# A change to a kernel

A Trainium2 kernel in raw Bass. Each change is traced through the code before it is run; then its result is given, and at the end why.

## The kernel

This version passes the check below. Parts that the changes do not touch are left out, as marked.

~~~python
from contextlib import ExitStack
import concourse.bass as bass
from concourse import mybir
F32 = mybir.dt.float32
BF16 = mybir.dt.bfloat16
I32 = mybir.dt.int32
ALU = mybir.AluOpType
ACT = mybir.ActivationFunctionType
AX_X = mybir.AxisListType.X
P = 128
N = 3125
E = 50000
D = 256
K2 = D // P
TILES = -(-E // P)
BLOCKS = -(-N // P)
NODES = BLOCKS * P
RING = 8
UNROLL = 2 * RING
STEPS = -(-(TILES + BLOCKS - 1) // UNROLL) * UNROLL
SPAD = 512
CHUNKS = SPAD // P
assert TILES <= SPAD and STEPS <= SPAD
NCOL = 400
NGROUP = NODES // NCOL
TRS = 5
ROW = D + 1
EPS = 1e-5
RESET = -2e38
LOW = -1e30
SM_EPS = 1e-9
LAYERS = 3
FAR = 1e6
FUNCS = {"Relu": ACT.Relu, "Copy": ACT.Copy, "Sqrt": ACT.Sqrt, "Identity": ACT.Identity,
         "Sigmoid": ACT.Sigmoid, "Tanh": ACT.Tanh}
REL2, REL8 = 2, 8
GROUPS = [
# ... lines 38 to 44 left out
BIASES = ["bp1", "bm1", "bm2", "bm3", "ln2_g", "ln2_b", "ln3_g", "ln3_b", "b_in", "bp_0", "bp_1", "bp_2",
# ... lines 46 to 77 left out
def ln(src, centred, squares):
    return [("dense", "mean", [src], "M", "Copy", None), ("centre", src, centred, squares),
            ("dense", "mean", [squares], "M", "Sqrt", None), ("recip",)]
def gnn_kernel(nc, edges, xT, weights, biases, out, table, table_rel, table_typ, spill, resets):
    PLAN = plan()
    FIRST = {kind: [n for n, s in enumerate(PLAN) if s[0] == kind][0] for kind in {s[0] for s in PLAN}}
    with ExitStack() as ctx:
        def sb(name, shape, dt=F32):
            return ctx.enter_context(nc.sbuf_tensor(name, shape, dt))
        def sem(name):
            return ctx.enter_context(nc.semaphore(name))
        X = sb("X", [P, K2, NODES])
        H = sb("H", [P, K2, NODES])
        B = sb("B", [P, K2, NODES])
        C = sb("C", [P, K2, NODES])
        AM = sb("AM", [P, BLOCKS * ROW + NODES])
        A = AM[:, 0:BLOCKS * ROW].rearrange("p (b r) -> p b r", r=ROW)
        M = AM[:, BLOCKS * ROW:].rearrange("p (o n) -> p o n", o=1)
        G = AM[:, 0:BLOCKS * 3 * D // 2].bitcast(BF16).rearrange("p (b s d) -> p b s d", s=3, d=D)
        BIG = {"X": X, "H": H, "B": B, "C": C, "M": M}
        def window(h, c):
            return C[:, c, h * 4 * P:(h + 1) * 4 * P]
        W = sb("W", [P, max(sum(k * m for _, k, m in g) for g in GROUPS)])
        Wfold = sb("Wfold", [P, 2, K2, D])
        bias = sb("bias", [P, len(BIASES), K2])
        ring = sb("ring", [P, RING, ROW])
        work = sb("work", [P, 2 * TRS * D])
        stage_in = work[:, 0:TRS * D].rearrange("p (k d) -> p k d", d=D)
        stage_out = work[:, TRS * D:].rearrange("p (k d) -> p k d", d=D)
        ohot = work[:, 0:RING * P].rearrange("p (k e) -> p k e", e=P)
        ohot_bf = work[:, 0:RING * P // 2].bitcast(BF16).rearrange("p (k e) -> p k e", e=P)
        back = work[:, 1024:1536].rearrange("p (k d) -> p k d", d=D)
        junk = work[:, 1536:1792]
        resetw = work[:, 1792:2304].bitcast(BF16).rearrange("p (h e) -> p h e", h=2)
        ohT = work[:, 2304:2432].bitcast(BF16).rearrange("p (k e) -> p k e", e=P)
        ident = sb("ident", [P, P])
        identb = sb("identb", [P, P], BF16)
        ones = sb("ones", [P, P])
        meanw = sb("meanw", [P, K2, P])
        epsc = sb("epsc", [P, 1])
# ... lines 118 to 133 left out
        sm_a = stage_in[:, 0:2, :].rearrange("p a d -> p (a d)").rearrange("p (c e) -> p c e", e=P)
        sm_b = stage_in[:, 2:4, :].rearrange("p a d -> p (a d)").rearrange("p (c e) -> p c e", e=P)
        sm_c = stage_out[:, 0:2, :].rearrange("p a d -> p (a d)").rearrange("p (c e) -> p c e", e=P)
        PS = ctx.enter_context(nc.psum_tensor("PS", [P, 8, 512], F32))
        PSB = PS[:].rearrange("p b e -> p (b e)").bitcast(BF16).rearrange("p (b e) -> p b e", b=8)
        flatB = B[:].rearrange("p c n -> p (c n)")
        flatC = C[:].rearrange("p c n -> p (c n)")
        flatH = H[:].rearrange("p c n -> p (c n)")
        edge_int = flatB[:, 0:6 * SPAD].bitcast(I32).rearrange("p (a c e) -> p a c e", a=6, e=P)
        scratch = flatB[:, 6 * SPAD:7 * SPAD]
        counts = flatB[:, 7 * SPAD:7 * SPAD + 32]
        small = flatB[:, 7 * SPAD + 32:7 * SPAD + 224].rearrange("p (j b) -> p j b", b=32)
        bound = flatB[:, 7 * SPAD + 224:7 * SPAD + 224 + BLOCKS + 1]
        ge2 = flatB[:, 7 * SPAD + 256:7 * SPAD + 256 + BLOCKS]
# ... lines 148 to 151 left out
        diag = flatH[:, 0:2 * SPAD].rearrange("p (a s) -> p a s", a=2)
        row128 = flatH[:, 2 * SPAD:3 * SPAD]
        pick = flatH[:, 3 * SPAD:7 * SPAD].rearrange("p (c s) -> p c s", c=CHUNKS)
        reset_flat = flatH[:, 7 * SPAD:7 * SPAD + SPAD // 2].bitcast(BF16)
        reset_bf = reset_flat.rearrange("p (c e) -> p c e", e=P)
        def flat_of(rows):
            return (rows if isinstance(rows, bass.AP) else rows[:]).rearrange("p c e -> p (c e)")
        def wide(k):
            base, at = (flatB, k) if k < 3 else (flatC, k - 3)
            return base[:, at * REL8 * D:(at + 1) * REL8 * D]
        wview = {}
        for g in GROUPS:
            at = 0
# ... lines 165 to 170 left out
        def bias_of(name, c):
            return bias[:, BIASES.index(name), c:c + 1]
        stage_done = sem("stage_done")
# ... lines 174 to 190 left out
        slot_free = sem("slot_free")
        spilled = [sem(f"spilled{k}") for k in range(RING)]
        passed = sem("passed")
# ... lines 194 to 198 left out
        oh_made = sem("oh_made")
        oh_tr = sem("oh_tr")
        oht_in = sem("oht_in")
        expanded = sem("expanded")
        summed = sem("summed")
        added = sem("added")
        moved = sem("moved")
        stored = sem("stored")
        block = ctx.enter_context(nc.Block())
        def before(n, kinds):
            return sum(1 for s in PLAN[:n] if s[0] in kinds)
        def groups_before(n):
            return (sum(NGROUP * halves_out(s) for s in PLAN[:n] if s[0] == "dense")
                    + 4 * BLOCKS * before(n, ("table8",)))
        def halves_out(s):
            return 1 if s[1] in ("mean", "W1", "W2") else 2
        TR = ("table", "untranspose", "split")
        TR8 = TR + ("table8",)
        EDGE = ("maxpool", "score", "attend", "sum")
        GATHERS = ("maxpool", "score", "sum")
        SUMS = ("maxpool", "attend", "sum")
        split_step = sem("split_step")
        def pe_hands(n):
            return 4 * before(n, ("steps",)) + before(n, ("fold",)) + 6 * before(n, ("softmax",))
        def dve_hands(n):
            return 4 * before(n, ("steps",)) + 5 * before(n, ("softmax",))
        def one(rows, at):
            return rows[bass.ds(at, 1)].rearrange("o p d -> (o p) d")
        def begin(eng, n):
            if n:
                eng.wait_ge(stage_done, n)
        def block_regs(eng, s, count=4):
            regs = nc.values_load_multi_w_load_instructions(
                blk[0:1, bass.ds(s, count)], engines=(eng.engine,), min_val=0, max_val=BLOCKS - 1,
                skip_runtime_bounds_check_because="the table is cut to the last block")[1]
            return regs
        @block.gpsimd
        def _(pool):
# ... lines 237 to 240 left out
            pool.memset(carry[:], LOW)
            pool.memset(ident[:], 0.0).then_inc(consts, 1)
            pool.iota(iota_row[:], pattern=[[1, P]], base=0, channel_multiplier=0,
                      allow_small_or_imprecise_dtypes=True)
            pool.iota(tail[:], pattern=[[P, CHUNKS]], base=0, channel_multiplier=1,
                      allow_small_or_imprecise_dtypes=True)
            pool.wait_ge(consts, 1)
            pool.affine_select(out=ident[:], in_=ident[:], compare_op=ALU.not_equal, fill=1.0, base=0,
                               pattern=[[-1, P]], channel_multiplier=1).then_inc(consts, 1)
            pool.wait_ge(consts, 2)
            pool.tensor_copy(identb[:], ident[:]).then_inc(consts, 1)
            for n, s in enumerate(PLAN):
                if s[0] not in ("maxpool", "score", "sum"):
                    continue
                begin(pool, n)
                gathers = before(n, ("maxpool", "score", "sum")) * STEPS
                uses = before(n, EDGE) * STEPS
                spills = 1 + before(n, ("score",)) * (STEPS // RING)
                src = {"rel": table_rel, "typ": table_typ}.get(s[-1], table)
                ids = idx[s[-1]] if s[0] == "sum" else idx["src"]
                with pool.Fori(0, STEPS // UNROLL) as i:
                    for h in range(2):
                        pool.wait_ge(slot_free, i * UNROLL + (uses + h * RING + 1))
                        pool.tensor_copy(idx_now[:, h, :], ids[:, bass.ds(i * UNROLL + h * RING, RING)]).then_inc(staged, 1)
                        pool.wait_ge(staged, i * 2 + (gathers // RING + h + 1))
                        for k in range(RING):
                            pool.wait_ge(slot_free, i * UNROLL + (uses + h * RING + k + 1))
                            if s[0] == "score":
                                pool.wait_ge(spilled[k], i * 32 + 16 * (spills + h))
                            pool.sem_inc(passed, 1)
                            pool.indirect_dma_start(
                                ring[:, k, 0:D], None, src,
                                bass.IndirectOffsetOnAxis(ap=idx_now[:, h, k:k + 1], axis=0)).then_inc(gathered[k], 16)
        @block.sync
        def _(sp):
# ... lines 276 to 357 left out
        def _(act):
            for n, s in enumerate(PLAN):
                if s[0] == "dense":
# ... lines 361 to 364 left out
                    with act.Fori(0, NGROUP // 2) as i:
                        for j in range(2 * halves):
# ... lines 367 to 377 left out
                            nc.scalar.activation(dst[:, j % halves, cols], PS[:, bank, 0:NCOL], fn, **more).then_inc(mm_out, 1)
                    act.wait_ge(mm_out, g0 + NGROUP * halves + 4)
                    act.sem_inc(stage_done, 1)
                elif s[0] in TR:
                    begin(act, n)
                    u = before(n, TR8) * BLOCKS
                    with act.Fori(0, BLOCKS // TRS) as i:
                        for k in range(TRS):
                            act.wait_ge(tr_done, i * TRS + (u + k + 1))
                            dst = stage_in[:, k, :]
                            if s[0] == "untranspose":
                                src = A[:, bass.ds(i * TRS + k, 1), 0:D].rearrange("p o d -> p (o d)")
                                if s[1]:
                                    nc.scalar.activation(dst, src, ACT.Copy, scale=rcol[:, bass.ds(i * TRS + k, 1)]).then_inc(tr_in, 1)
                                else:
                                    nc.scalar.activation(dst, src, ACT.Copy).then_inc(tr_in, 1)
                            else:
                                src = BIG[s[1]][:, :, bass.ds(i * (TRS * P) + k * P, P)]
                                nc.scalar.activation(dst.rearrange("p (c e) -> p c e", c=K2), src, ACT.Copy).then_inc(tr_in, 1)
                elif s[0] == "centre":
                    h0 = 2 * before(n, ("centre",))
                    for c in range(K2):
                        act.wait_ge(half_ready, h0 + c + 1)
                        last = nc.scalar.activation(BIG[s[3]][:, c, :], BIG[s[2]][:, c, :], ACT.Square)
                    last.then_inc(stage_done, 1)
                elif s[0] == "tanh":
                    begin(act, n)
                    nc.scalar.activation(BIG[s[1]][:], BIG[s[1]][:], ACT.Tanh).then_inc(stage_done, 1)
                elif s[0] == "table8":
                    g0 = groups_before(n)
                    with act.Fori(0, BLOCKS // TRS) as i:
                        for k in range(TRS):
                            act.wait_ge(tabled[k], i * 16 + 16 * (1 + before(n, ("table",)) * (BLOCKS // TRS)))
                            for q in range(4):
                                act.wait_ge(mm_done, i * (4 * TRS) + (g0 + 4 * k + q + 1))
                                nc.scalar.activation(wide(k)[:, q * 512:(q + 1) * 512], PS[:, (4 * k + q) % 8, :],
                                                     ACT.Copy).then_inc(mm_out, 1)
                elif s[0] == "fold":
                    act.wait_ge(from_pe, pe_hands(n) + 1)
                    for f in range(2):
                        for c in range(K2):
                            last = nc.scalar.activation(Wfold[:, f, c, :], PS[:, 2 * f + c, 0:D], ACT.Copy)
                    last.then_inc(stage_done, 1)
                elif s[0] == "maxpool":
                    m = before(n, ("maxpool",)) * STEPS
                    with act.Fori(0, STEPS // RING) as i:
                        for k in range(RING):
                            act.wait_ge(back_tr, i * RING + (m + k + 1 + 8))
                            act.wait_ge(summed, i * RING + (m + k + 1 - 2 + RING))
                            nc.scalar.activation(back[:, k % 2, :], PS[:, 4 + k % 2, 0:D], ACT.Copy).then_inc(back_in, 1)
                elif s[0] == "score":
                    q = before(n, ("score",)) * STEPS
                    with act.Fori(0, STEPS // RING) as i:
                        for k in range(RING):
                            act.wait_ge(oh_tr, i * RING + (q + k + 1 + RING))
                            act.wait_ge(expanded, i * RING + (q + k + 1))
                            nc.scalar.activation(ohT[:, k % 2, :], PSB[:, k % 2, 0:P], ACT.Copy).then_inc(oht_in, 1)
                elif s[0] == "softmax":
                    act.wait_ge(arg_ready, before(n, ("softmax",)) + 1)
                    nc.scalar.activation(sm_a, sm_c, ACT.Exp).then_inc(exp_done, 1)
        @block.tensor
        def _(pe):
            pe.wait_ge(consts, 3)
            for n, s in enumerate(PLAN):
# ... lines 442 to 535 left out
                elif s[0] == "maxpool":
                    begin(pe, n)
                    u = before(n, EDGE) * STEPS
                    g0 = before(n, GATHERS) * (STEPS // RING)
                    oh0 = before(n, EDGE) * (STEPS // 4)
                    m = before(n, ("maxpool",)) * STEPS
                    a0 = before(n, SUMS) * STEPS
                    def to_features(i, h):
                        pe.wait_ge(win_max, i * 2 + (m // 4 + h + 1))
                        for k4 in range(4):
                            k = 4 * h + k4
                            pe.wait_ge(gathered[k], i * 16 + 16 * (g0 + 1))
                            for c in range(K2):
                                last = nc.tensor.transpose(PS[:, 2 * h + c, k4 * P:(k4 + 1) * P],
                                                           ring[:, k, c * P:(c + 1) * P], ident[:])
                            last.then_inc(slot_free, 1)
                    def to_edges(i, k):
                        pe.wait_ge(back_in, i * RING + (m + k + 1))
                        for c in range(K2):
                            last = nc.tensor.transpose(PS[:, 4 + k % 2, c * P:(c + 1) * P],
                                                       window(k // 4, c)[:, (k % 4) * P:(k % 4 + 1) * P], ident[:])
                        last.then_inc(back_tr, 1)
                    def to_nodes(i, k):
                        pe.wait_ge(back_in, i * RING + (m + k + 1 + 2))
                        pe.wait_ge(added, i * RING + (a0 + k + 1))
                        nc.tensor.matmul(PS[:, 6 + k % 2, 0:D], ohot[:, k, :], back[:, k % 2, :],
                                         start=True, stop=True).then_inc(summed, 1)
                    def body(i, final):
                        for h in range(2):
                            if h == 0:
                                to_features(i, 1)
                            elif not final:
                                to_features(i + 1, 0)
                            pe.wait_ge(win_max, i * 2 + (m // 4 + h + 1 + 2))
                            pe.wait_ge(oh_made, i * 2 + (oh0 + h + 1))
                            to_edges(i, 4 * h)
                            for k in range(4 * h, 4 * h + 4):
                                if k % 4 < 3:
                                    to_edges(i, k + 1)
                                to_nodes(i, k)
# ... lines 576 to 579 left out
                elif s[0] == "score":
# ... lines 581 to 584 left out
                    def turn(i, k):
                        if k % 4 == 0:
                            pe.wait_ge(oh_made, i * 2 + (oh0 + k // 4 + 1))
                        pe.wait_ge(oht_in, i * RING + (q + k + 1))
                        nc.tensor.transpose(PSB[:, k % 2, 0:P], ohot_bf[:, k, :], identb[:]).then_inc(oh_tr, 1)
                    def body(i, final):
                        for k in range(RING):
                            if k % 4 == 0:
                                blocks = block_regs(pe, i * RING + k)
                            if k < RING - 1:
                                turn(i, k + 1)
                            elif not final:
                                turn(i + 1, 0)
                            pe.wait_ge(oht_in, i * RING + (q + k + 1 + 2))
                            pe.wait_ge(slot_free, i * RING + (u + k + 1 + 4))
                            for part in range(3):
                                rows = G[:, bass.ds(blocks[k % 4], 1), part, :].rearrange("p o d -> p (o d)")
                                last = nc.tensor.matmul(PS[:, 2 + k % 4, 0:D], ohT[:, k % 2, :], rhs=rows,
                                                        start=(part == 0), stop=(part == 2))
                            last.then_inc(expanded, 1)
                    turn(0, 0)
                    with pe.Fori(0, STEPS // RING - 1) as i:
                        body(i, False)
                    body(STEPS // RING - 1, True)
                elif s[0] in ("sum", "attend"):
                    begin(pe, n)
                    landed = reloaded if s[0] == "attend" else gathered
                    g0 = before(n, ("attend",) if s[0] == "attend" else GATHERS) * (STEPS // RING)
                    oh0 = before(n, EDGE) * (STEPS // 4)
                    a0 = before(n, SUMS) * STEPS
                    with pe.Fori(0, STEPS // RING) as i:
                        for k in range(RING):
                            if k % 4 == 0:
                                pe.wait_ge(oh_made, i * 2 + (oh0 + k // 4 + 1))
                            pe.wait_ge(landed[k], i * 16 + 16 * (g0 + 1))
                            pe.wait_ge(added, i * RING + (a0 + k + 1 - 4 + 2))
                            nc.tensor.matmul(PS[:, k % 4, 0:ROW], ohot[:, k, :], ring[:, k, :],
                                             start=True, stop=True).then_inc(slot_free, 1)
        @block.vector
        def _(dve):
            done = [0]
            def link(ins):
                done[0] += 1
                ins.then_inc(vec, 1)
                dve.wait_ge(vec, done[0])
            V = nc.vector
            V.memset(ring[:, :, D:ROW], 1.0).then_inc(slot_free, RING)
            V.memset(rcol[:], 0.0).then_inc(mm_out, 4)
            for s_, c_ in ((tr_done, TRS), (tr_out, TRS), (win_max, 2), (back_tr, 8), (back_in, 2), (oh_tr, RING),
                           (oht_in, 2), (expanded, 2), (summed, RING), (added, 2), (moved, 1)):
                dve.sem_inc(s_, c_)
            def one_hots(i, h, loc, scale=None, bf=False):
                if scale is None:
                    to = (ohot_bf if bf else ohot)[:, 4 * h:4 * h + 4, :]
                    at = loc[:, bass.ds(i * RING + 4 * h, 4)].rearrange("p (k o) -> p k o", o=1).to_broadcast([P, 4, P])
                    row = iota_row[:].rearrange("p (o e) -> p o e", o=1).to_broadcast([P, 4, P])
                    V.tensor_tensor(to, row, at, ALU.is_equal).then_inc(oh_made, 1)
                else:
                    for k in range(4 * h, 4 * h + 4):
                        last = V.tensor_scalar(ohot[:, k, :], iota_row[:], loc[:, bass.ds(i * RING + k, 1)],
                                               scale[:, bass.ds(i * RING + k, 1)], ALU.is_equal, ALU.mult)
                    last.then_inc(oh_made, 1)
            for n, s in enumerate(PLAN):
# ... lines 648 to 719 left out
                elif s[0] == "centre":
                    begin(dve, n)
                    for c in range(K2):
                        V.tensor_tensor(BIG[s[2]][:, c, :], BIG[s[1]][:, c, :], M[:, 0, :], ALU.subtract).then_inc(half_ready, 1)
                elif s[0] == "recip":
                    begin(dve, n)
                    V.reciprocal(M[:, 0, :], M[:, 0, :]).then_inc(stage_done, 1)
                elif s[0] == "relu_mul":
                    begin(dve, n)
                    for c in range(K2):
                        last = V.scalar_tensor_tensor(BIG[s[1]][:, c, :], BIG[s[2]][:, c, :], 0.0, M[:, 0, :], ALU.max, ALU.mult)
                    last.then_inc(stage_done, 1)
                elif s[0] == "affine":
                    begin(dve, n)
# ... lines 734 to 736 left out
                    link(last)
                    for c in range(K2):
                        last = V.tensor_scalar(x[:, c, :], x[:, c, :], bias_of(s[3], c), None, ALU.add)
                    last.then_inc(stage_done, 1)
                elif s[0] in ("add", "mul"):
                    begin(dve, n)
                    V.tensor_tensor(BIG[s[1]][:], BIG[s[1]][:], BIG[s[2]][:], ALU.add if s[0] == "add" else ALU.mult)\
                     .then_inc(stage_done, 1)
                elif s[0] == "add_relu":
                    begin(dve, n)
                    link(V.tensor_tensor(BIG[s[1]][:], BIG[s[1]][:], BIG[s[2]][:], ALU.add))
                    V.tensor_scalar(BIG[s[1]][:], BIG[s[1]][:], 0.0, None, ALU.max).then_inc(stage_done, 1)
                elif s[0] in TR:
                    u = before(n, TR8) * BLOCKS
                    v = before(n, TR) * BLOCKS
                    t = before(n, ("table",)) * (BLOCKS // TRS)
                    with dve.Fori(0, BLOCKS // TRS) as i:
                        for k in range(TRS):
# ... lines 755 to 759 left out
                            elif s[0] == "untranspose":
                                V.tensor_copy(BIG[s[2]][:, :, bass.ds(i * (TRS * P) + k * P, P)],
                                              PS[:, k, 0:D].rearrange("p (c e) -> p c e", c=K2)).then_inc(tr_out, 1)
                            else:
                                parts = [G[:, bass.ds(i * TRS + k, 1), a, :].rearrange("p o d -> p (o d)") for a in range(3)]
                                rest = stage_out[:, k, :]
                                b0 = before(n, ("split",)) * 4 * BLOCKS
                                for a in range(2):
                                    V.tensor_copy(parts[a], PS[:, k, 0:D] if a == 0 else rest).then_inc(split_step, 1)
                                    dve.wait_ge(split_step, i * (4 * TRS) + (b0 + 4 * k + 2 * a + 1))
                                    V.tensor_tensor(rest, PS[:, k, 0:D] if a == 0 else rest, parts[a], ALU.subtract)\
# ... lines 771 to 776 left out
                elif s[0] == "table8":
                    begin(dve, n)
                    u = before(n, TR8) * BLOCKS
                    with dve.Fori(0, BLOCKS // TRS) as i:
                        for k in range(TRS):
                            dve.wait_ge(tr_done, i * TRS + (u + k + 1))
                            V.tensor_copy(stage_in[:, k, :].rearrange("p (c e) -> p c e", c=K2),
                                          H[:, :, bass.ds(i * (TRS * P) + k * P, P)]).then_inc(tr_in, 1)
                elif s[0] == "maxpool":
                    begin(dve, n)
                    u = before(n, EDGE) * STEPS
                    m = before(n, ("maxpool",)) * STEPS
                    a0 = before(n, SUMS) * STEPS
                    link(V.memset(A, 0.0))
                    def scans(i, h):
                        dve.wait_ge(win_max, i * 2 + (m // 4 + h + 2))
                        dve.wait_ge(back_tr, i * RING + (m + 4 * h + 4))
                        dve.wait_ge(slot_free, i * RING + (u + 4 * h + 4 + RING))
                        dve.wait_ge(reset_in[h], i * 16 + 16 * (m // RING + 1))
                        for c in range(K2):
                            last = V.tensor_tensor_scan(window(h, c), resetw[:, h, :], PS[:, 2 * h + c, :],
                                                        window(1 - h, c)[:, 4 * P - 1:4 * P], ALU.add, ALU.max)
                        last.then_inc(win_max, 1)
                        one_hots(i, h, eloc)
                    def body(i, final):
                        for h in range(2):
                            if h == 0:
                                scans(i, 1)
                            elif not final:
                                scans(i + 1, 0)
                            blocks = block_regs(dve, i * RING + 4 * h)
                            for k in range(4 * h, 4 * h + 4):
                                dve.wait_ge(summed, i * RING + (m + k + 1 + RING))
                                dve.wait_ge(added, i * RING + (a0 + k + 2))
                                to = A[:, bass.ds(blocks[k % 4], 1), 0:D].rearrange("p o d -> p (o d)")
                                V.tensor_tensor(to, to, PS[:, 6 + k % 2, 0:D], ALU.add).then_inc(added, 1)
                    scans(0, 0)
                    with dve.Fori(0, STEPS // RING - 1) as i:
                        body(i, False)
                    body(STEPS // RING - 1, True)
                    dve.wait_ge(added, a0 + STEPS + 2)
                    dve.sem_inc(stage_done, 1)
                elif s[0] == "score":
# ... lines 820 to 823 left out
                    def body(i, final):
                        dve.wait_ge(moved, i + (q // RING + 1))
                        for h in range(2):
                            for k in range(4 * h, 4 * h + 4):
                                dve.wait_ge(expanded, i * RING + (q + k + 1 + 2))
                                dve.wait_ge(gathered[k], i * 16 + 16 * (g0 + 1))
                                dve.wait_ge(slot_free, i * RING + (u + k + RING))
                                V.tensor_tensor_reduce(junk, PS[:, 2 + k % 4, 0:D], ring[:, k, 0:D], 1.0, 0.0,
                                                       ALU.mult, ALU.add, score8[:, k:k + 1]).then_inc(slot_free, 1)
                            if not final:
                                one_hots(i + 1, h, dloc, bf=True)
                        dve.wait_ge(slot_free, i * RING + (u + RING + RING))
                        V.tensor_copy(score[:, bass.ds(i * RING, RING)], score8[:]).then_inc(moved, 1)
                    for h in range(2):
                        one_hots(0, h, dloc, bf=True)
                    with dve.Fori(0, STEPS // RING - 1) as i:
                        body(i, False)
                    body(STEPS // RING - 1, True)
                elif s[0] in ("sum", "attend"):
                    begin(dve, n)
                    u = before(n, EDGE) * STEPS
                    a0 = before(n, SUMS) * STEPS
                    link(V.memset(A, 0.0))
                    scale = score if s[0] == "attend" else None
                    def body(i, final):
                        for h in range(2):
                            blocks = block_regs(dve, i * RING + 4 * h)
                            for k in range(4 * h, 4 * h + 4):
                                dve.wait_ge(slot_free, i * RING + (u + k + 1 + RING))
                                dve.wait_ge(added, i * RING + (a0 + k + 2))
                                to = A[:, bass.ds(blocks[k % 4], 1), :].rearrange("p o d -> p (o d)")
                                V.tensor_tensor(to, to, PS[:, k % 4, 0:ROW], ALU.add).then_inc(added, 1)
                            if not final:
                                one_hots(i + 1, h, dloc, scale)
                    for h in range(2):
                        one_hots(0, h, dloc, scale)
                    with dve.Fori(0, STEPS // RING - 1) as i:
                        body(i, False)
                    body(STEPS // RING - 1, True)
                    dve.wait_ge(added, a0 + STEPS + 2)
                    total = A[:, :, D:ROW].rearrange("p b o -> p (b o)")
                    if s[0] == "attend":
                        link(V.tensor_scalar(rcol[:], total, SM_EPS, None, ALU.add))
                    else:
                        link(V.tensor_scalar(rcol[:], total, 1.0, None, ALU.max))
                    V.reciprocal(rcol[:], rcol[:]).then_inc(stage_done, 1)
                elif s[0] == "softmax":
                    f0 = pe_hands(n)
# ... lines 872 to 878 left out
                    dve.wait_ge(from_pe, f0 + 2)
                    V.tensor_tensor_scan(carry[0:1, 1:SPAD + 1], rowhas[0:1, 0, :], PS[0:1, 1, :], LOW, ALU.add, ALU.max).then_inc(to_pe, 1)
                    dve.wait_ge(from_pe, f0 + 3)
                    link(V.tensor_copy(carry_col[:], PS[:, 2, 0:CHUNKS]))
# ... lines 883 to 903 left out
def edge_rows(src, dst, type2, type8):
    import numpy as np
    pad = SPAD * P - E
    d = np.concatenate([np.full(1, -1, np.int32), dst, np.full(pad + 1, 9999, np.int32)])
    zero = np.zeros(pad, np.int32)
    rest = [np.concatenate([a, zero]) for a in (src, type2, type8)]
    return np.stack([d[1:-1], d[:-2], d[2:], *rest])
def kernel(**inputs):
# ... lines 912 to 915 left out
    def halves(w):
        return w.reshape(w.shape[0] // P, P, w.shape[1]).transpose(1, 0, 2)
    def group(ws):
        return np.concatenate([halves(w).reshape(P, -1) for w in ws], axis=1)
# ... lines 920 to 943 left out
    def put(name, v):
        arrays[name] = np.ascontiguousarray(v)
        return nc.dram_tensor(name, v.shape, mybir.dt.from_np(v.dtype), kind="ExternalInput").ap()
    e = put("edges", edge_rows(a["src"], a["dst"], a["edge_type_2"], a["edge_type_8"]))
    args = [e, put("xT", xT), [put(f"w{i}", v) for i, v in enumerate(w)], put("bias_in", bias)]
    args.append(nc.dram_tensor("outT", (P, K2, N), F32, kind="ExternalOutput").ap())
    for name, shape, dt in (("table", (NODES, D), F32), ("table_rel", (REL2 * NODES, D), F32),
                            ("table_typ", (REL8 * NODES, D), F32), ("spill", (STEPS, P, D), F32), ("resets", (SPAD, P), BF16)):
        args.append(nc.dram_tensor(name, shape, dt, kind="Internal").ap())
# ... lines 953 to 957 left out
~~~

## The check

Each version is built for the chip and then run in the instruction-level simulator with its race detector on. The run must end, and the outputs must be finite and agree with the reference within bounds. A version can fail by a data race, a semaphore race, a deadlock, NaN or inf, wrong values, a read of memory that it has not written, or a refusal by the build. The simulator fills memory that was never written with NaN and refuses most reads of bytes that still belong to an earlier tile. The race detector takes semaphore waits and drains, with what follows from them, as order. Queue order serves between TensorE's matmuls and transposes, except in the row-tile case below; on another engine it does not order a compute instruction's write after an earlier compute instruction's read, whatever the distance. It also counts as data races, when nothing orders them, two engines on one PSUM bank and 32-partition quadrant, reads included; two matmuls from different row tiles of one tiling mode into one bank and quadrant; and two Pool instructions in which different Q7 cores both read or both write the same 16 partitions, the cores being counted from each operand's start partition. A wait on an engine's compute instruction covers its earlier compute instructions. Most reads of SBUF or PSUM bytes last written under another tensor's name are refused, padding included.

## Change 1, to the kernel above

~~~diff
--- before.py
+++ after.py
@@ -87,11 +87,13 @@
         def sem(name):
             return ctx.enter_context(nc.semaphore(name))
         X = sb("X", [P, K2, NODES])
-        H = sb("H", [P, K2, NODES])
+        HC = sb("HC", [P, 2 * K2 * NODES])
+        H = HC[:, 0:K2 * NODES].rearrange("p (c n) -> p c n", c=K2)
+        C = HC[:, K2 * NODES:].rearrange("p (c n) -> p c n", c=K2)
         B = sb("B", [P, K2, NODES])
-        C = sb("C", [P, K2, NODES])
         AM = sb("AM", [P, BLOCKS * ROW + NODES])
         A = AM[:, 0:BLOCKS * ROW].rearrange("p (b r) -> p b r", r=ROW)
+        A2 = HC[:, 2 * K2 * NODES - BLOCKS * ROW:].rearrange("p (b r) -> p b r", r=ROW)
         M = AM[:, BLOCKS * ROW:].rearrange("p (o n) -> p o n", o=1)
         G = AM[:, 0:BLOCKS * 3 * D // 2].bitcast(BF16).rearrange("p (b s d) -> p b s d", s=3, d=D)
         BIG = {"X": X, "H": H, "B": B, "C": C, "M": M}
@@ -108,6 +110,7 @@
         ohot_bf = work[:, 0:RING * P // 2].bitcast(BF16).rearrange("p (k e) -> p k e", e=P)
         back = work[:, 1024:1536].rearrange("p (k d) -> p k d", d=D)
         junk = work[:, 1536:1792]
+        odd_rows = work[:, 1024:1024 + 2 * ROW].rearrange("p (k r) -> p k r", r=ROW)
         resetw = work[:, 1792:2304].bitcast(BF16).rearrange("p (h e) -> p h e", h=2)
         ohT = work[:, 2304:2432].bitcast(BF16).rearrange("p (k e) -> p k e", e=P)
         ident = sb("ident", [P, P])
@@ -137,8 +140,8 @@
         PS = ctx.enter_context(nc.psum_tensor("PS", [P, 8, 512], F32))
         PSB = PS[:].rearrange("p b e -> p (b e)").bitcast(BF16).rearrange("p (b e) -> p b e", b=8)
         flatB = B[:].rearrange("p c n -> p (c n)")
-        flatC = C[:].rearrange("p c n -> p (c n)")
-        flatH = H[:].rearrange("p c n -> p (c n)")
+        flatC = HC[:, K2 * NODES:]
+        flatH = HC[:, 0:K2 * NODES]
         edge_int = flatB[:, 0:6 * SPAD].bitcast(I32).rearrange("p (a c e) -> p a c e", a=6, e=P)
         scratch = flatB[:, 6 * SPAD:7 * SPAD]
         counts = flatB[:, 7 * SPAD:7 * SPAD + 32]
@@ -155,7 +158,7 @@
         reset_flat = flatH[:, 7 * SPAD:7 * SPAD + SPAD // 2].bitcast(BF16)
         reset_bf = reset_flat.rearrange("p (c e) -> p c e", e=P)
         def flat_of(rows):
-            return (rows if isinstance(rows, bass.AP) else rows[:]).rearrange("p c e -> p (c e)")
+            return rows[:, :, :].rearrange("p c e -> p (c e)")
         def wide(k):
             base, at = (flatB, k) if k < 3 else (flatC, k - 3)
             return base[:, at * REL8 * D:(at + 1) * REL8 * D]
@@ -202,6 +205,10 @@
         expanded = sem("expanded")
         summed = sem("summed")
         added = sem("added")
+        even_added = sem("even_added")
+        odd_out = sem("odd_out")
+        odd_added = sem("odd_added")
+        cleared = sem("cleared")
         moved = sem("moved")
         stored = sem("stored")
         block = ctx.enter_context(nc.Block())
@@ -216,7 +223,6 @@
         TR8 = TR + ("table8",)
         EDGE = ("maxpool", "score", "attend", "sum")
         GATHERS = ("maxpool", "score", "sum")
-        SUMS = ("maxpool", "attend", "sum")
         split_step = sem("split_step")
         def pe_hands(n):
             return 4 * before(n, ("steps",)) + before(n, ("fold",)) + 6 * before(n, ("softmax",))
@@ -227,7 +233,7 @@
         def begin(eng, n):
             if n:
                 eng.wait_ge(stage_done, n)
-        def block_regs(eng, s, count=4):
+        def block_regs(eng, s, count=RING):
             regs = nc.values_load_multi_w_load_instructions(
                 blk[0:1, bass.ds(s, count)], engines=(eng.engine,), min_val=0, max_val=BLOCKS - 1,
                 skip_runtime_bounds_check_because="the table is cut to the last block")[1]
@@ -250,6 +256,19 @@
             pool.wait_ge(consts, 2)
             pool.tensor_copy(identb[:], ident[:]).then_inc(consts, 1)
             for n, s in enumerate(PLAN):
+                if s[0] == "attend":
+                    begin(pool, n)
+                    e0 = before(n, ("attend",)) * (STEPS // 2)
+                    pool.memset(A2, 0.0).then_inc(cleared, 1)
+                    pool.wait_ge(cleared, before(n, ("attend",)) + 1)
+                    with pool.Fori(0, STEPS // RING) as i:
+                        blocks = block_regs(pool, i * RING)
+                        for k in range(1, RING, 2):
+                            pool.wait_ge(odd_out, i * (RING // 2) + (e0 + k // 2 + 1 + 2))
+                            pool.wait_ge(odd_added, i * (RING // 2) + (e0 + k // 2 + 2))
+                            pool.sem_inc(passed, 1)
+                            to = A2[:, bass.ds(blocks[k], 1), :].rearrange("p o d -> p (o d)")
+                            pool.tensor_tensor(to, to, odd_rows[:, k // 2 % 2, :], ALU.add).then_inc(odd_added, 1)
                 if s[0] not in ("maxpool", "score", "sum"):
                     continue
                 begin(pool, n)
@@ -402,7 +421,7 @@
                     last.then_inc(stage_done, 1)
                 elif s[0] == "tanh":
                     begin(act, n)
-                    nc.scalar.activation(BIG[s[1]][:], BIG[s[1]][:], ACT.Tanh).then_inc(stage_done, 1)
+                    nc.scalar.activation(BIG[s[1]][:, :, :], BIG[s[1]][:, :, :], ACT.Tanh).then_inc(stage_done, 1)
                 elif s[0] == "table8":
                     g0 = groups_before(n)
                     with act.Fori(0, BLOCKS // TRS) as i:
@@ -432,6 +451,15 @@
                             act.wait_ge(oh_tr, i * RING + (q + k + 1 + RING))
                             act.wait_ge(expanded, i * RING + (q + k + 1))
                             nc.scalar.activation(ohT[:, k % 2, :], PSB[:, k % 2, 0:P], ACT.Copy).then_inc(oht_in, 1)
+                elif s[0] == "attend":
+                    begin(act, n)
+                    u = before(n, EDGE) * STEPS
+                    e0 = before(n, ("attend",)) * (STEPS // 2)
+                    with act.Fori(0, STEPS // RING) as i:
+                        for k in range(1, RING, 2):
+                            act.wait_ge(slot_free, i * RING + (u + k + 1 + RING))
+                            act.wait_ge(odd_added, i * (RING // 2) + (e0 + k // 2 + 1))
+                            nc.scalar.activation(odd_rows[:, k // 2 % 2, :], PS[:, k % 4, 0:ROW], ACT.Copy).then_inc(odd_out, 1)
                 elif s[0] == "softmax":
                     act.wait_ge(arg_ready, before(n, ("softmax",)) + 1)
                     nc.scalar.activation(sm_a, sm_c, ACT.Exp).then_inc(exp_done, 1)
@@ -539,7 +567,7 @@
                     g0 = before(n, GATHERS) * (STEPS // RING)
                     oh0 = before(n, EDGE) * (STEPS // 4)
                     m = before(n, ("maxpool",)) * STEPS
-                    a0 = before(n, SUMS) * STEPS
+                    a0 = before(n, ("maxpool", "sum")) * STEPS
                     def to_features(i, h):
                         pe.wait_ge(win_max, i * 2 + (m // 4 + h + 1))
                         for k4 in range(4):
@@ -588,9 +616,8 @@
                         pe.wait_ge(oht_in, i * RING + (q + k + 1))
                         nc.tensor.transpose(PSB[:, k % 2, 0:P], ohot_bf[:, k, :], identb[:]).then_inc(oh_tr, 1)
                     def body(i, final):
+                        blocks = block_regs(pe, i * RING)
                         for k in range(RING):
-                            if k % 4 == 0:
-                                blocks = block_regs(pe, i * RING + k)
                             if k < RING - 1:
                                 turn(i, k + 1)
                             elif not final:
@@ -598,7 +625,7 @@
                             pe.wait_ge(oht_in, i * RING + (q + k + 1 + 2))
                             pe.wait_ge(slot_free, i * RING + (u + k + 1 + 4))
                             for part in range(3):
-                                rows = G[:, bass.ds(blocks[k % 4], 1), part, :].rearrange("p o d -> p (o d)")
+                                rows = G[:, bass.ds(blocks[k], 1), part, :].rearrange("p o d -> p (o d)")
                                 last = nc.tensor.matmul(PS[:, 2 + k % 4, 0:D], ohT[:, k % 2, :], rhs=rows,
                                                         start=(part == 0), stop=(part == 2))
                             last.then_inc(expanded, 1)
@@ -608,16 +635,20 @@
                     body(STEPS // RING - 1, True)
                 elif s[0] in ("sum", "attend"):
                     begin(pe, n)
+                    e0 = before(n, ("attend",)) * (STEPS // 2)
                     landed = reloaded if s[0] == "attend" else gathered
                     g0 = before(n, ("attend",) if s[0] == "attend" else GATHERS) * (STEPS // RING)
                     oh0 = before(n, EDGE) * (STEPS // 4)
-                    a0 = before(n, SUMS) * STEPS
+                    a0 = before(n, ("maxpool", "sum")) * STEPS
                     with pe.Fori(0, STEPS // RING) as i:
                         for k in range(RING):
                             if k % 4 == 0:
                                 pe.wait_ge(oh_made, i * 2 + (oh0 + k // 4 + 1))
                             pe.wait_ge(landed[k], i * 16 + 16 * (g0 + 1))
-                            pe.wait_ge(added, i * RING + (a0 + k + 1 - 4 + 2))
+                            if s[0] == "sum":
+                                pe.wait_ge(added, i * RING + (a0 + k + 1 - 4 + 2))
+                            else:
+                                pe.wait_ge(odd_out if k % 2 else even_added, i * (RING // 2) + (e0 + k // 2 + 1))
                             nc.tensor.matmul(PS[:, k % 4, 0:ROW], ohot[:, k, :], ring[:, k, :],
                                              start=True, stop=True).then_inc(slot_free, 1)
         @block.vector
@@ -631,7 +662,8 @@
             V.memset(ring[:, :, D:ROW], 1.0).then_inc(slot_free, RING)
             V.memset(rcol[:], 0.0).then_inc(mm_out, 4)
             for s_, c_ in ((tr_done, TRS), (tr_out, TRS), (win_max, 2), (back_tr, 8), (back_in, 2), (oh_tr, RING),
-                           (oht_in, 2), (expanded, 2), (summed, RING), (added, 2), (moved, 1)):
+                           (oht_in, 2), (expanded, 2), (summed, RING), (added, 2), (moved, 1), (even_added, 2),
+                           (odd_out, 2), (odd_added, 2)):
                 dve.sem_inc(s_, c_)
             def one_hots(i, h, loc, scale=None, bf=False):
                 if scale is None:
@@ -740,12 +772,12 @@
                     last.then_inc(stage_done, 1)
                 elif s[0] in ("add", "mul"):
                     begin(dve, n)
-                    V.tensor_tensor(BIG[s[1]][:], BIG[s[1]][:], BIG[s[2]][:], ALU.add if s[0] == "add" else ALU.mult)\
+                    V.tensor_tensor(BIG[s[1]][:, :, :], BIG[s[1]][:, :, :], BIG[s[2]][:, :, :], ALU.add if s[0] == "add" else ALU.mult)\
                      .then_inc(stage_done, 1)
                 elif s[0] == "add_relu":
                     begin(dve, n)
-                    link(V.tensor_tensor(BIG[s[1]][:], BIG[s[1]][:], BIG[s[2]][:], ALU.add))
-                    V.tensor_scalar(BIG[s[1]][:], BIG[s[1]][:], 0.0, None, ALU.max).then_inc(stage_done, 1)
+                    link(V.tensor_tensor(BIG[s[1]][:, :, :], BIG[s[1]][:, :, :], BIG[s[2]][:, :, :], ALU.add))
+                    V.tensor_scalar(BIG[s[1]][:, :, :], BIG[s[1]][:, :, :], 0.0, None, ALU.max).then_inc(stage_done, 1)
                 elif s[0] in TR:
                     u = before(n, TR8) * BLOCKS
                     v = before(n, TR) * BLOCKS
@@ -786,7 +818,7 @@
                     begin(dve, n)
                     u = before(n, EDGE) * STEPS
                     m = before(n, ("maxpool",)) * STEPS
-                    a0 = before(n, SUMS) * STEPS
+                    a0 = before(n, ("maxpool", "sum")) * STEPS
                     link(V.memset(A, 0.0))
                     def scans(i, h):
                         dve.wait_ge(win_max, i * 2 + (m // 4 + h + 2))
@@ -799,16 +831,16 @@
                         last.then_inc(win_max, 1)
                         one_hots(i, h, eloc)
                     def body(i, final):
+                        blocks = block_regs(dve, i * RING)
                         for h in range(2):
                             if h == 0:
                                 scans(i, 1)
                             elif not final:
                                 scans(i + 1, 0)
-                            blocks = block_regs(dve, i * RING + 4 * h)
                             for k in range(4 * h, 4 * h + 4):
                                 dve.wait_ge(summed, i * RING + (m + k + 1 + RING))
                                 dve.wait_ge(added, i * RING + (a0 + k + 2))
-                                to = A[:, bass.ds(blocks[k % 4], 1), 0:D].rearrange("p o d -> p (o d)")
+                                to = A[:, bass.ds(blocks[k], 1), 0:D].rearrange("p o d -> p (o d)")
                                 V.tensor_tensor(to, to, PS[:, 6 + k % 2, 0:D], ALU.add).then_inc(added, 1)
                     scans(0, 0)
                     with dve.Fori(0, STEPS // RING - 1) as i:
@@ -842,25 +874,38 @@
                 elif s[0] in ("sum", "attend"):
                     begin(dve, n)
                     u = before(n, EDGE) * STEPS
-                    a0 = before(n, SUMS) * STEPS
+                    a0 = before(n, ("maxpool", "sum")) * STEPS
+                    e0 = before(n, ("attend",)) * (STEPS // 2)
                     link(V.memset(A, 0.0))
                     scale = score if s[0] == "attend" else None
                     def body(i, final):
+                        blocks = block_regs(dve, i * RING)
                         for h in range(2):
-                            blocks = block_regs(dve, i * RING + 4 * h)
                             for k in range(4 * h, 4 * h + 4):
+                                if s[0] == "attend" and k % 2:
+                                    continue
                                 dve.wait_ge(slot_free, i * RING + (u + k + 1 + RING))
-                                dve.wait_ge(added, i * RING + (a0 + k + 2))
-                                to = A[:, bass.ds(blocks[k % 4], 1), :].rearrange("p o d -> p (o d)")
-                                V.tensor_tensor(to, to, PS[:, k % 4, 0:ROW], ALU.add).then_inc(added, 1)
+                                to = A[:, bass.ds(blocks[k], 1), :].rearrange("p o d -> p (o d)")
+                                if s[0] == "attend":
+                                    dve.wait_ge(even_added, i * (RING // 2) + (e0 + k // 2 + 2))
+                                    V.tensor_tensor(to, to, PS[:, k % 4, 0:ROW], ALU.add).then_inc(even_added, 1)
+                                else:
+                                    dve.wait_ge(added, i * RING + (a0 + k + 2))
+                                    V.tensor_tensor(to, to, PS[:, k % 4, 0:ROW], ALU.add).then_inc(added, 1)
                             if not final:
+                                dve.wait_ge(slot_free, i * RING + (u + 4 * h + 4 + RING))
                                 one_hots(i + 1, h, dloc, scale)
                     for h in range(2):
                         one_hots(0, h, dloc, scale)
                     with dve.Fori(0, STEPS // RING - 1) as i:
                         body(i, False)
                     body(STEPS // RING - 1, True)
-                    dve.wait_ge(added, a0 + STEPS + 2)
+                    if s[0] == "attend":
+                        dve.wait_ge(even_added, e0 + STEPS // 2 + 2)
+                        dve.wait_ge(odd_added, e0 + STEPS // 2 + 2)
+                        link(V.tensor_tensor(A, A, A2, ALU.add))
+                    else:
+                        dve.wait_ge(added, a0 + STEPS + 2)
                     total = A[:, :, D:ROW].rearrange("p b o -> p (b o)")
                     if s[0] == "attend":
                         link(V.tensor_scalar(rcol[:], total, SM_EPS, None, ALU.add))
~~~

### Trace

1. Hunks in order.
- `HC` replaces `H` and `C`. `H` is columns 0:6400 and `C` is 6400:12800. `A2` is the last 25·257 = 6425 columns.
- `odd_rows` is `work[1024:1538]`, two slots of 257. `flatC` and `flatH` become slices of `HC`, and `flat_of` slices three ways.
- Four semaphores are added: `even_added`, `odd_out`, `odd_added`, `cleared`. `SUMS` is gone, and `block_regs` loads 8 by default.
- Pool gains an `attend` branch: memset of `A2`, then adds of odd steps. ACT gains an `attend` branch that copies odd banks 1 and 3 into `odd_rows`.
- Index forms change in tanh, add, mul and add_relu.
- PE: `a0` counts maxpool and sum only, `score` loads 8 registers per trip, and attend matmuls wait on `even_added` or `odd_out`.
- DVE: three more starting increments, blocks loaded once per trip, even steps only in attend, a `slot_free` wait before `one_hots`, and a final `A + A2`.

2. Sizes. NODES = 3200, TILES = 391, STEPS = 416, so there are 52 trips of 8 and 208 odd steps. `HC` has 12800 columns, the sum of the two former tensors, so space does not grow. `A2` starts at 12800 − 6425 = 6375, which is 25 columns inside `H`.

3. Does that overlap damage `H`? Columns 6375:6400 are `H[:, 1, 3175:3200]`. N is 3125, so these are padding nodes. The values left there are sums of block 0 of `A2`, written first by `pool.memset(A2, 0.0)` and finite. Dense work treats each node column separately, and source indices stay below 3125. A padding row times a one-hot zero is zero while finite. The overlap reaches no real node.

4. Is `C` live across attend? The plan is left out. The printed lines show `C` as the scan window in maxpool and as `wide(k)` in table8. No printed attend line reads it. Whether a plan entry keeps a value there is not decidable here, and the verdict cannot rest on it.

5. `work` in attend. `ohot` takes 0:1024 and `odd_rows` 1024:1538. `junk` (1536:1792) and `back` belong to the score and maxpool stages, and `begin(act, n)` puts the copies after them. `resetw` starts at 1792. No overlap with live bytes appears.

6. PE waits. All three new running counters start at 2. For trip 0, k=0 needs `even_added` ≥ 1 and k=2 needs 2, both met at once. k=4 reuses bank 0 and needs 3, which the add of k=0 gives. k=1 and k=3 need `odd_out` 1 and 2; k=5 reuses bank 1 and needs 3, reached by ACT's copy of k=1. In trip 10, k=6 needs 40+3+1 = 44. The add of k=2, index 41, raises the counter to 2+42 = 44, and k=2 was the last user of bank 2. Last trip, k=7: 204+3+1 = 208, given by odd index 205 (k=3): 2+206 = 208. In a second attend `e0` = 208 and the counter stands at 210, while the first wait asks 209. The counts hold.

7. ACT waits. For k=1, `slot_free` ≥ u+10 is matmul k=1 complete, counting the initial 8. `odd_added` for index j is `e0+j+1`; slot j%2 was last read by add j−2, which leaves 2+(j−2)+1 = j+1. So the overwrite of `odd_rows` follows Pool's read. At j=0 and j=1 the starting 2 suffices.

8. Pool waits. `odd_out` ≥ `e0+j+3` is copy j complete. `odd_added` ≥ `e0+j+2` is add j−1 complete, which orders the read-modify-write when two odd steps hit one block. The memset is followed by `pool.wait_ge(cleared, ... + 1)`. Operands are all SBUF from partition 0, so GpSimd touches no PSUM and cores stay on their own partitions.

9. Bank conflicts? DVE reads banks 0 and 2, ACT reads 1 and 3, and PE rewrites a bank only after its reader's increment, by step 6. DVE and ACT can read together, but in different banks. The Trainium skill's PSUM page counts collisions per bank and quadrant, so none arises.

10. Removed waits. DVE formerly waited on matmul 4h+3 before remaking its half of `ohot`. With odd k skipped, the last even wait covers only 4h+2. The added `dve.wait_ge(slot_free, i * RING + (u + 4 * h + 4 + RING))` is exactly k=4h+3. That would otherwise have been a write under PE's read, and the line shuts it.

11. Same-engine adds on `A`. Even index j waits `e0+j+2`, which is add j−1 complete. `link(V.memset(A, 0.0))` stands before the first. At the end `even_added` ≥ e0+210 and `odd_added` ≥ e0+210 cover indices 207 on both chains. `link(V.tensor_tensor(A, A, A2, ALU.add))` then precedes `total`, so the weight column from odd steps is included before the reciprocal.

12. `added` no longer moves in attend, and every printed base now counts only maxpool and sum. Sum's first DVE wait of a0+2 equals the value left by earlier such stages. An unseen use of `SUMS` would be a build error; none is printed.

13. Deadlock? PE k=5 waits on ACT's k=1, which needs matmul k=1 and a free slot. Pool needs only that copy and its previous add. DVE's `one_hots(i+1, 0)` needs matmul k=3, whose odd and even waits point backward. PE needs that one-hot only in trip i+1. All edges go back in time, so no ring forms.

14. Semaphore order. The starting increments are on DVE before its first stage, and later increments come from one engine each: DVE, ACT, Pool. Pool's and ACT's first ones sit behind `begin`. `passed` gains 208 increments per attend. No printed line waits on it; lines in the sync part are left out.

15. Registers and views. Eight loaded values per trip instead of four; `blk` reads at i·8 up to 408+8 = 416 stay within STEPS. `blocks[k]` now matches k 0..7 in every changed loop. `A` and `M` were already slices used as operands, so `H` and `C` as slices follow a form in use, and `window` and `BIG` index them with three indices. All accesses to those bytes carry the name `HC`.

16. Weighing. No printed line gives a fault. The riskiest new access is Pool's add from `odd_rows` into `A2` over old `C` bytes. Its order is closed by the `odd_out` and `odd_added` waits and by the final `odd_added` wait before DVE reads. What remains open is the liveness of `C` in the unseen plan, and hidden waits on `passed`. The forecast is a pass, with wrong values as the main alternative.

Verdict before the run: it passes the check (chance of passing: 77 in 100).

### Result

The version passed the check.

## Why change 1 passed

A near version failed with a data race:

~~~text
RaceCondition: Single-core race (core 0)
WRITE(work) without proper synchronization with prior op READ(work) which is PE instruction #8841, but this WRITE is only synchronized with PE instructions through #8840.
Prior Instruction I-8616 :  PE Matmult wait:S[odd_out]>=R[PE_tmp_8610] out=[dt.float32@PS_set+1536:[[4096, 128], [1, 257]]] in=[dt.float32@ring_set+771:[[2056, 128], [1, 257]], dt.float32@work_set+384:[[2560, 128], [1, 128]]] start_tensor_calc=True stop_tensor_calc=True tile_size=(128, 128) tile_position=(0, 0)  update:S[slot_free]++1
[cut]
~~~

From that version to this one:

~~~diff
--- before.py
+++ after.py
@@ -894,4 +894,5 @@
                                     V.tensor_tensor(to, to, PS[:, k % 4, 0:ROW], ALU.add).then_inc(added, 1)
                             if not final:
+                                dve.wait_ge(slot_free, i * RING + (u + 4 * h + 4 + RING))
                                 one_hots(i + 1, h, dloc, scale)
                     for h in range(2):
~~~

The easiest place to break is the reuse of `ohot`. In attend, DVE now skips odd `k`, so its last `slot_free` wait in each half is for k = 4h+2. `one_hots(i + 1, h, dloc, scale)` then rewrites slots 4h to 4h+3, while the matmul of k = 4h+3 may still be reading its slot.

The line `dve.wait_ge(slot_free, i * RING + (u + 4 * h + 4 + RING))` asks for exactly that matmul: u+12 for h = 0 in trip 0, that is 8 starting counts and four matmuls.

The near version lacks only this line. Its message names a write of `work` against PE instruction #8841, covered only through #8840. The read starts at `work_set+384` = 3·128, with `ring_set+771` = 3·257 and `PS_set+1536` = bank 3, so it is the k = 3 matmul. It waits on `odd_out`, as odd attend steps do. The message does not print the writer; it is likely the `V.tensor_scalar` in `one_hots`.

Before the change DVE added every `k`, so its wait for k = 4h+3 covered this read. The rule comes from the check: waits make order between engines.

The other new path holds too: `odd_out` orders copy before Pool's add, `odd_added` orders that add before slot reuse and before `A + A2`.

On a chip. No chip run of this version is shown, and a pass in the simulator leaves that open.

The trace in hindsight. The forecast was right. Step 10 decided it: it found the wait lost with odd `k` and the line that restores it, the pair the near version races on. Steps 6, 7, 8 and 11 recount correctly.

One false step. Step 15: "Eight loaded values per trip instead of four"; the earlier code called `block_regs` twice a trip with four each, so eight values were loaded then too, and only the number held at once rises from four to eight.

Step 4 (liveness of `C`) and step 14 (waits on `passed`) rested on left-out lines. Step 3's bound on source indices rested on inputs that are not printed. The pass settles these doubts for the check.

To carry over. When alternate steps of a consumer loop move to another engine, list what each dropped wait also protected, such as the reuse of a matmul's SBUF operand, and find the line that now waits for the last matmul reading it.
